# Group-normalised sign convolution, then patch-FFT gated depthwise block, both residual

A Trainium2 kernel in raw Bass, and a series of changes to it. Each change is traced through the code, then its result is given.

The kernel walks 32 images of 64 channels by 112 by 112, each as 14 strips of eight rows, with one program per engine ordered only by semaphores. `X[C:128]` holds the input image and `X[0:C]` the result of the first residual; the input is normalised into fp16 high and low parts in `S`, and the Tensor engine convolves `S` with the signs in `csign`. For the second block each strip is normalised into `xn`, transposed, taken through the patch basis, `w_in`, the filter and the inverse basis into the ring buffer `h`, and then through the depthwise taps, the gelu gate and `w_out`. While image b is in the second block, the Scalar, Vector, Tensor and Pool engines gather the statistics of image b + 1 (`statx`, `ngmx`, `varx`, `rstdx`) and normalise it. All matmul results share the eight PSUM banks of `PS`, whose reuse is ordered by counts such as `act_h`, `dve_hf`, `pe_xT` and `act_xT`.

## The reference

~~~python
import numpy as np
import jax
import jax.numpy as jnp
def _softmax(x, axis=-1):
    return jax.nn.softmax(x, axis=axis)
def _gelu(x):
    return jax.nn.gelu(x, approximate=True)
def _silu(x):
    return jax.nn.silu(x)
def _sigmoid(x):
    return jax.nn.sigmoid(x)
def _layernorm(x, axis=-1, eps=1e-5):
    m = jnp.mean(x, axis=axis, keepdims=True)
    v = jnp.var(x, axis=axis, keepdims=True)
    return (x - m) / jnp.sqrt(v + eps)
def _scatter_add(tgt, idx, src, axis=0):
    return tgt.at[idx].add(src)
def _segment_sum(src, seg, n):
    return jax.ops.segment_sum(src, seg, n)
kernel_name = 'mk_conv_preact_d2_conv_nchw64_3ab5a7'
def setup_inputs(seed: int = 0):
    np.random.seed(seed)
    _w = jnp.asarray
    def _rec_inputs():
        import jax
        import jax.numpy as jnp
        _gk = jax.random.key(seed)
        x = -0.0002091 + 1 * jax.random.normal(jax.random.fold_in(_gk, 1), (32, 64, 112, 112), jnp.float32)
        return x
    x = _rec_inputs()
    def _L0_conv_setup():
        import jax, jax.numpy as jnp
        import numpy as np
        STRIDE = 1
        PADDING = 1
        key = jax.random.key(seed)
        k1, k2 = jax.random.split(key)
        inp = jax.random.normal(k1, (32, 64, 112, 112), dtype=jnp.float32)
        fan_out = 64 * 3 * 3
        weight = jax.random.normal(k2, (64, 64, 3, 3), dtype=jnp.float32) * jnp.sqrt(2.0 / fan_out)
        alpha = jnp.ones((64, 1, 1, 1), dtype=jnp.float32)
        return {'input': inp, 'weight': weight, 'alpha': alpha}
    _L0_conv_all = _L0_conv_setup()
    _L0_conv_in = {k: v for k, v in _L0_conv_all.items() if k in ('weight', 'alpha', )}
    del _L0_conv_all
    def _L1_conv_setup():
        import jax, jax.numpy as jnp
        from jax import lax
        import numpy as np
        B, DIM, HF, H, W, P = (4, 64, 128, 256, 256, 8)
        key = jax.random.key(seed)
        k0, k1, k2, k3, k4 = jax.random.split(key, 5)
        C2 = 2 * HF
        x = jax.random.normal(k0, (B, DIM, H, W), dtype=jnp.float32)
        w_in = jax.random.normal(k1, (C2, DIM), dtype=jnp.float32) * 0.05
        w_dw = jax.random.normal(k2, (C2, 1, 3, 3), dtype=jnp.float32) * 0.1
        fft_filt = 1.0 + 0.1 * jax.random.normal(k3, (C2, 1, 1, P, P // 2 + 1), dtype=jnp.float32)
        w_out = jax.random.normal(k4, (DIM, HF), dtype=jnp.float32) * 0.05
        return {'x': x, 'w_in': w_in, 'w_dw': w_dw, 'fft_filt': fft_filt, 'w_out': w_out}
    _L1_conv_all = _L1_conv_setup()
    _L1_conv_in = {k: v for k, v in _L1_conv_all.items() if k in ('w_in', 'w_dw', 'fft_filt', 'w_out', )}
    del _L1_conv_all
    return {
        "x": x,
        "L0_conv_weight": _L0_conv_in["weight"],
        "L0_conv_alpha": _L0_conv_in["alpha"],
        "L1_conv_w_in": _L1_conv_in["w_in"],
        "L1_conv_w_dw": _L1_conv_in["w_dw"],
        "L1_conv_fft_filt": _L1_conv_in["fft_filt"],
        "L1_conv_w_out": _L1_conv_in["w_out"],
    }
def reference(x, L0_conv_weight, L0_conv_alpha, L1_conv_w_in, L1_conv_w_dw, L1_conv_fft_filt, L1_conv_w_out):
    import jax
    import jax.numpy as jnp
    def _L0_conv_ref(input, weight, alpha):
        import jax, jax.numpy as jnp
        import numpy as np
        STRIDE = 1
        PADDING = 1
        sign = jnp.where(weight >= 0, 1.0, -1.0).astype(weight.dtype)
        binary_weight = sign * alpha
        bw = jax.lax.stop_gradient(binary_weight - weight) + weight
        out = jax.lax.conv_general_dilated(input, bw, window_strides=(STRIDE, STRIDE), padding=((PADDING, PADDING), (PADDING, PADDING)), dimension_numbers=('NCHW', 'OIHW', 'NCHW'))
        return out
    def _L1_conv_ref(x, w_in, w_dw, fft_filt, w_out):
        import jax, jax.numpy as jnp
        from jax import lax
        import numpy as np
        B, DIM, HF, H, W, P = (4, 64, 128, 256, 256, 8)
        h = jnp.einsum('oc,bchw->bohw', w_in, x)
        b, c, hh, ww = h.shape
        hp = h.reshape(b, c, hh // P, P, ww // P, P).transpose(0, 1, 2, 4, 3, 5)
        f = jnp.fft.rfft2(hp.astype(jnp.float32)) * fft_filt
        hp = jnp.fft.irfft2(f, s=(P, P))
        h = hp.transpose(0, 1, 2, 4, 3, 5).reshape(b, c, hh, ww)
        h = lax.conv_general_dilated(h, w_dw, (1, 1), 'SAME', feature_group_count=c, dimension_numbers=('NCHW', 'OIHW', 'NCHW'))
        x1, x2 = jnp.split(h, 2, axis=1)
        g = jax.nn.gelu(x1, approximate=False) * x2
        return jnp.einsum('oc,bchw->bohw', w_out, g)
    def _gn(v, G=32, eps=1e-5):
        B_, C_, H_, W_ = v.shape
        g = v.reshape(B_, G, C_ // G, H_, W_)
        m = jnp.mean(g, axis=(2, 3, 4), keepdims=True)
        s = jnp.var(g, axis=(2, 3, 4), keepdims=True)
        return ((g - m) / jnp.sqrt(s + eps)).reshape(v.shape)
    def _ln_c(v, eps=1e-6):
        m = jnp.mean(v, axis=1, keepdims=True)
        s = jnp.var(v, axis=1, keepdims=True)
        return (v - m) / jnp.sqrt(s + eps)
    def _ln_t(v, eps=1e-5):
        m = jnp.mean(v, axis=-1, keepdims=True)
        s = jnp.var(v, axis=-1, keepdims=True)
        return (v - m) / jnp.sqrt(s + eps)
    def _to_tokens(v):
        B_, C_, H_, W_ = v.shape
        return v.reshape(B_, C_, H_ * W_).transpose(0, 2, 1)
    def _from_tokens(t, like):
        B_, C_, H_, W_ = like.shape
        return t.transpose(0, 2, 1).reshape(B_, C_, H_, W_)
    x = x + _L0_conv_ref(_gn(x), L0_conv_weight, L0_conv_alpha)
    x = x + _L1_conv_ref(_gn(x), L1_conv_w_in, L1_conv_w_dw, L1_conv_fft_filt, L1_conv_w_out)
    return x
_drawn_inputs = setup_inputs
def setup_inputs(seed=0):
    import zlib
    import numpy as np
    out = dict(_drawn_inputs(seed))
    spreads = {'L0_conv_alpha': (1.0, 0.2)}
    factors = {'L1_conv_w_in': 8.0, 'L1_conv_w_dw': 8.0, 'L1_conv_fft_filt': 8.0, 'L1_conv_w_out': 8.0}
    for name, (base, spread) in spreads.items():
        noise = np.random.default_rng([zlib.crc32(name.encode()), seed]).standard_normal(out[name].shape)
        drawn = base * np.exp(spread * noise) if base else spread * noise
        out[name] = jnp.asarray(drawn.astype(out[name].dtype))
    for name, factor in factors.items():
        out[name] = (out[name] * factor).astype(out[name].dtype)
    return out
~~~

## The kernel

This version passes the check below.

~~~python
import numpy as np
import concourse.bass as bass
from concourse import mybir
from contextlib import ExitStack
F32 = mybir.dt.float32
F16 = mybir.dt.float16
ACT = mybir.ActivationFunctionType
ALU = mybir.AluOpType
AX = mybir.AxisListType
P = 8
C = 64
C2 = 256
HC = 128
ROWS = P
BW = 2 * P
BPX = P * BW
GN_EPS = 1e-5
RING_STRIPS = 7
PE_TAPS = [(0, 0), (0, -1), (0, 1)]
DVE_TAPS = [(-1, -1), (-1, 0), (-1, 1), (1, -1), (1, 0), (1, 1)]
def patch_basis():
    r, s = np.meshgrid(np.arange(P), np.arange(P), indexing="ij")
    columns, picks = [], []
    for k2 in range(P // 2 + 1):
        edge = k2 in (0, P // 2)
        for k1 in range(P // 2 + 1 if edge else P):
            angle = 2 * np.pi * (k1 * r + k2 * s) / P
            mirror = (-k1) % P if edge else k1
            for wave in (np.cos(angle), np.sin(angle)):
                norm = np.sqrt((wave ** 2).sum())
                if norm > 1e-6:
                    columns.append((wave / norm).reshape(-1))
                    picks.append((k1 * (P // 2 + 1) + k2, mirror * (P // 2 + 1) + k2))
    basis = np.stack(columns, axis=1)
    assert basis.shape == (P * P, P * P) and np.allclose(basis.T @ basis, np.eye(P * P))
    return basis, picks
def shape_constants():
    basis, picks = patch_basis()
    px = [(r * BW + patch * P + s) for patch in range(2) for r in range(P) for s in range(P)]
    forward = np.zeros((BPX, BPX))
    pick = np.zeros((P * (P // 2 + 1), BPX))
    for patch in range(2):
        at = px[patch * P * P:(patch + 1) * P * P]
        forward[np.ix_(at, range(patch * P * P, (patch + 1) * P * P))] = basis
        for f, (a, b) in enumerate(picks):
            pick[a, patch * P * P + f] += 0.5
            pick[b, patch * P * P + f] += 0.5
    pair = np.kron(np.eye(HC // 2), np.full((2, 2), 0.5))
    return {"forward": forward, "inverse": forward.T, "pick": pick, "pair": pair, "identity": np.eye(HC)}
def build(nc, x, conv_w, alpha, w_in, w_dw, filt, w_out, forward, inverse, pick, pair, identity, out):
    B, _, H, W = x.shape
    STRIPS = H // ROWS
    NBLK = W // BW
    NPX = ROWS * W
    TILE = NPX // 2
    PITCH = W + 2
    RING = RING_STRIPS * ROWS
    NF = P * (P // 2 + 1)
    IMG = H * W
    ctx = ExitStack()
    with ctx:
        def sb(name, shape, dt=F32):
            return ctx.enter_context(nc.sbuf_tensor(name, shape, dt))
        def sem(name):
            return ctx.enter_context(nc.semaphore(name))
        c_fwd = sb("c_fwd", [BPX, BPX])
        c_inv = sb("c_inv", [BPX, BPX])
        c_pick = sb("c_pick", [NF, BPX])
        c_pair = sb("c_pair", [128, 128])
        c_id = sb("c_id", [128, 128])
        alpha_sb = sb("alpha_sb", [128, 1])
        win_sb = sb("win_sb", [C, C2])
        wdw_sb = sb("wdw_sb", [HC, 2, 9])
        filt_sb = sb("filt_sb", [NF, C2])
        wout_sb = sb("wout_sb", [HC, C])
        craw = sb("craw", [128, 9, C])
        cge = sb("cge", [128, 9, C])
        csign = sb("csign", [128, 4, 3, 128], F16)
        mult = sb("mult", [BPX, C2])
        diag = sb("diag", [HC, 2, len(PE_TAPS), HC])
        X = sb("X", [128, H, W])
        S = sb("S", [128, H + 2, PITCH], F16)
        n32 = sb("n32", [128, 2, ROWS, W])
        junk = sb("junk", [128, NPX])
        sums = sb("sums", [128, 2, STRIPS])
        statx = sb("statx", [128, 2])
        ngmx = sb("ngmx", [128, 1])
        varx = sb("varx", [128, 1])
        vex = sb("vex", [128, 1])
        rstdx = sb("rstdx", [128, 1])
        nbx = sb("nbx", [128, 1])
        bn = sb("bn", [C, 2 * STRIPS, 6])
        mv = sb("mv", [128, 2])
        dev = sb("dev", [128, 1])
        m_half = sb("m_half", [128, 1])
        spread = sb("spread", [128, 1])
        gm1 = sb("gm1", [128, 1])
        ve1 = sb("ve1", [128, 1])
        rstd1 = sb("rstd1", [128, 1])
        nb1 = sb("nb1", [128, 1])
        xn = sb("xn", [128, NBLK, ROWS, BW])
        xT = sb("xT", [BPX, NBLK, C])
        xf = sb("xf", [C, NBLK, BPX])
        hf = sb("hf", [BPX, NBLK, C2])
        h = sb("h", [HC, 2, RING, PITCH])
        gel = sb("gel", [HC, NPX])
        g = sb("g", [HC, NPX])
        o = sb("o", [C, 2, NPX])
        PS = ctx.enter_context(nc.psum_tensor("PS", [128, 8, 512], F32))
        bank = [PS[:, i, :] for i in range(8)]
        def banks(a, n, m=128):
            return PS[0:m, a:a + 2, :].rearrange("p a b -> p (a b)")[:, 0:n]
        dma_const = sem("dma_const")
        dma_conv = sem("dma_conv")
        dma_x = sem("dma_x")
        dma_out = [sem("dma_out0"), sem("dma_out1")]
        pool_zero = sem("pool_zero")
        pool_lo = sem("pool_lo")
        pool_rstdx = sem("pool_rstdx")
        pool_rstd1 = sem("pool_rstd1")
        dve_prep = sem("dve_prep")
        dve_csign = sem("dve_csign")
        dve_sq = sem("dve_sq")
        pe_mult = sem("pe_mult")
        pe_statx = sem("pe_statx")
        pe_stat1 = sem("pe_stat1")
        pe_conv = sem("pe_conv")
        pe_xT = sem("pe_xT")
        pe_xf = sem("pe_xf")
        pe_hf = sem("pe_hf")
        pe_h = sem("pe_h")
        pe_dwA = sem("pe_dwA")
        pe_dwB = sem("pe_dwB")
        pe_out = sem("pe_out")
        act_sum = sem("act_sum")
        act_statx = sem("act_statx")
        act_n32 = sem("act_n32")
        act_hi = sem("act_hi")
        act_xn = sem("act_xn")
        act_xT = sem("act_xT")
        act_xf = sem("act_xf")
        act_h = sem("act_h")
        act_gel = sem("act_gel")
        dve_statx = sem("dve_statx")
        dve_conv = sem("dve_conv")
        dve_bn = sem("dve_bn")
        dve_stat1 = sem("dve_stat1")
        dve_tap = sem("dve_tap")
        dve_hf = sem("dve_hf")
        dve_g = sem("dve_g")
        dve_o = sem("dve_o")
        N_CONST = 10
        def tap_pieces(s, dy):
            rows = [i for i in range(ROWS) if 0 <= s * ROWS + i + dy < H]
            cuts = [i for i in rows[1:] if (s * ROWS + i + dy) % RING == 0]
            if len(rows) == ROWS and not cuts:
                return [(0, ROWS)]
            edges = sorted({rows[0], rows[-1] + 1, *cuts, *([ROWS // 2] if rows[0] < ROWS // 2 < rows[-1] + 1 else [])})
            return list(zip(edges[:-1], edges[1:]))
        TAP_OPS = [sum(len(tap_pieces(s, dy)) for dy, _ in DVE_TAPS) for s in range(STRIPS)]
        TAPS_IMG = 2 * sum(TAP_OPS)
        def tap_base(s, half):
            return 2 * sum(TAP_OPS[:s]) + (TAP_OPS[s] if half else 0)
        SUM_STEPS = {2 + j // 4: [] for j in range(STRIPS)}
        for j in range(STRIPS):
            SUM_STEPS[2 + j // 4].append(j)
        SQ_STEPS = {6: [], 7: [], 8: []}
        for j in range(STRIPS):
            SQ_STEPS[6 + j // 5].append(j)
        NORM_STEPS = {9: [], 10: [], 11: [], 12: [], 13: []}
        for j in range(STRIPS):
            NORM_STEPS[9 + j // 3].append(j)
        MEAN_STEP, VAR_STEP = 5, 8
        STEPS = STRIPS + 3
        block = ctx.enter_context(nc.Block())
        @block.sync
        def _(sp):
            for dst, src in ((c_fwd, forward), (c_inv, inverse), (c_pick, pick), (c_pair, pair), (c_id, identity),
                             (win_sb, w_in), (filt_sb, filt), (wout_sb, w_out)):
                sp.dma_start(dst[:], src).then_inc(dma_const, 16)
            sp.dma_start(wdw_sb[:], w_dw.rearrange("(a c) t -> c a t", a=2)).then_inc(dma_const, 16)
            sp.dma_start(alpha_sb[0:C], alpha).then_inc(dma_const, 16)
            sp.dma_start(X[C:128].rearrange("p a b -> p (a b)"), x[0].rearrange("c a b -> c (a b)")).then_inc(dma_x, 16)
            sp.dma_start(craw[0:C], conv_w).then_inc(dma_conv, 16)
            sp.dma_start(craw[C:128], conv_w).then_inc(dma_conv, 16)
            sp.dma_start(alpha_sb[C:128], alpha).then_inc(dma_conv, 16)
            def image(b, more):
                if more:
                    sp.wait_ge(dve_conv, b * 2 * STRIPS + 2 * STRIPS)
                    sp.dma_start(X[C:128].rearrange("p a b -> p (a b)"),
                                 x[b + 1].rearrange("c a b -> c (a b)")).then_inc(dma_x, 16)
                for s in range(STRIPS):
                    sp.wait_ge(dve_o, b * STRIPS + s + 1)
                    sp.dma_start(out[b, :, s * ROWS:(s + 1) * ROWS, :].rearrange("c a b -> c (a b)"),
                                 o[:, s % 2, :]).then_inc(dma_out[s % 2], 16)
            with sp.Fori(0, B - 1) as b:
                image(b, True)
            image(B - 1, False)
            sp.wait_ge(dma_out[0], B * 16 * ((STRIPS + 1) // 2))
            sp.wait_ge(dma_out[1], B * 16 * (STRIPS // 2))
        @block.gpsimd
        def _(pool):
            nc.gpsimd.memset(S[:], 0.0).then_inc(pool_zero, 1)
            nc.gpsimd.memset(h[:], 0.0).then_inc(pool_zero, 1)
            nc.gpsimd.memset(statx[:], 0.0).then_inc(pool_zero, 1)
            nc.gpsimd.memset(xn[:], 0.0).then_inc(pool_zero, 1)
            nc.gpsimd.memset(spread[:], 0.0).then_inc(pool_zero, 1)
            nc.gpsimd.memset(csign[:], 0.0).then_inc(pool_zero, 1)
            nc.gpsimd.memset(m_half[:], -0.5).then_inc(pool_zero, 1)
            pool.wait_ge(pool_zero, 7)
            def rstd_x(b):
                pool.wait_ge(dve_statx, b * 4 + 3)
                nc.gpsimd.tensor_tensor(rstdx[:], vex[:], m_half[:], ALU.pow).then_inc(pool_rstdx, 1)
            def rstd_1(b):
                pool.wait_ge(dve_stat1, b * 6 + 5)
                nc.gpsimd.tensor_tensor(rstd1[:], ve1[:], m_half[:], ALU.pow).then_inc(pool_rstd1, 1)
            def low_parts(b):
                for j in range(STRIPS):
                    pool.wait_ge(act_hi, b * STRIPS + j + 1)
                    rows = S[C:128, 1 + j * ROWS:1 + (j + 1) * ROWS, 1:1 + W]
                    nc.gpsimd.tensor_tensor(rows, n32[C:128, j % 2], rows, ALU.subtract).then_inc(pool_lo, 1)
            rstd_x(0)
            low_parts(0)
            with pool.Fori(0, B - 1) as b:
                rstd_1(b)
                rstd_x(b + 1)
                low_parts(b + 1)
            rstd_1(B - 1)
        @block.scalar
        def _(act):
            def sum_strip(b, j):
                if j == 0:
                    act.wait_ge(dma_x, b * 16 + 16)
                nc.scalar.activation(junk[C:128], X[C:128, j * ROWS:(j + 1) * ROWS, :].rearrange("p a b -> p (a b)"),
                                     ACT.Copy, accum_out=sums[C:128, 0, j:j + 1]).then_inc(act_sum, 1)
                act.wait_ge(act_sum, b * 2 * STRIPS + j + 1)
            def square_strip(b, j):
                if j == 0:
                    act.wait_ge(act_statx, b * 2 + 1)
                nc.scalar.activation(junk[C:128], X[C:128, j * ROWS:(j + 1) * ROWS, :].rearrange("p a b -> p (a b)"),
                                     ACT.Square, bias=ngmx[C:128], accum_out=sums[C:128, 1, j:j + 1]).then_inc(act_sum, 1)
                act.wait_ge(act_sum, b * 2 * STRIPS + STRIPS + j + 1)
            def mean_to_sbuf(b):
                act.wait_ge(pe_statx, b * 2 + 1)
                nc.scalar.mul(ngmx[:], bank[5][:, 0:1], -1.0 / IMG).then_inc(act_statx, 1)
            def variance_to_sbuf(b):
                act.wait_ge(pe_statx, b * 2 + 2)
                nc.scalar.mul(varx[:], bank[5][:, 0:1], 1.0 / IMG).then_inc(act_statx, 1)
            def normalise_strip(b, j):
                if j == 0:
                    act.wait_ge(dve_statx, b * 4 + 4)
                if j >= 2:
                    act.wait_ge(pool_lo, b * STRIPS + j - 1)
                elif j < 2:
                    act.wait_ge(pool_lo, b * STRIPS + j)
                nc.scalar.activation(n32[C:128, j % 2], X[C:128, j * ROWS:(j + 1) * ROWS, :], ACT.Identity,
                                     bias=nbx[C:128], scale=rstdx[C:128]).then_inc(act_n32, 1)
                act.wait_ge(act_n32, b * STRIPS + j + 1)
                nc.scalar.activation(S[0:C, 1 + j * ROWS:1 + (j + 1) * ROWS, 1:1 + W], n32[C:128, j % 2], ACT.Copy)
                nc.scalar.activation(S[C:128, 1 + j * ROWS:1 + (j + 1) * ROWS, 1:1 + W], n32[C:128, j % 2],
                                     ACT.Copy).then_inc(act_hi, 1)
            def image(b, more):
                for t in range(STEPS):
                    n, i, s = t, t - 1, t - 2
                    if n == 0:
                        act.wait_ge(dve_stat1, b * 6 + 6)
                        def normalise_x1(m):
                            if m >= 1:
                                act.wait_ge(pe_xT, b * STRIPS + m)
                            nc.scalar.activation(xn[0:C].rearrange("p k r c -> p r k c"),
                                                 X[0:C, m * ROWS:(m + 1) * ROWS, :].rearrange("p r (k c) -> p r k c", c=BW),
                                                 ACT.Identity, bias=nb1[0:C], scale=rstd1[0:C]).then_inc(act_xn, 1)
                        normalise_x1(0)
                    if 0 <= i < STRIPS:
                        ring = (i * ROWS) % RING
                        for half in range(2):
                            act.wait_ge(pe_h, b * 2 * STRIPS + 2 * i + half + 1)
                            if half == 0:
                                if i >= RING_STRIPS - 1:
                                    act.wait_ge(dve_tap, b * TAPS_IMG + tap_base(i - RING_STRIPS + 2, 0))
                                else:
                                    act.wait_ge(dve_tap, b * TAPS_IMG)
                            nc.scalar.activation(
                                h[:, half, ring:ring + ROWS, 1:1 + W].rearrange("p r (k c) -> p k r c", c=BW),
                                banks(4 + 2 * half, NBLK * BPX).rearrange("p (k r c) -> p k r c", k=NBLK, r=ROWS),
                                ACT.Copy).then_inc(act_h, 1)
                    if n < STRIPS:
                        act.wait_ge(pe_xT, b * STRIPS + n + 1)
                        if n >= 1:
                            act.wait_ge(pe_xf, b * STRIPS + n)
                        nc.scalar.activation(xT[:].rearrange("p k c -> p (k c)"), bank[4][:, 0:NBLK * C],
                                             ACT.Copy).then_inc(act_xT, 1)
                    if more and t == MEAN_STEP + 1:
                        mean_to_sbuf(b + 1)
                    if more and t == VAR_STEP + 1:
                        variance_to_sbuf(b + 1)
                    if n < STRIPS:
                        act.wait_ge(pe_xf, b * STRIPS + n + 1)
                        if n >= 1:
                            act.wait_ge(pe_hf, b * 2 * STRIPS + 2 * n)
                        nc.scalar.activation(xf[:].rearrange("p k f -> p (k f)"), banks(4, NBLK * BPX, C),
                                             ACT.Copy).then_inc(act_xf, 1)
                        if n + 1 < STRIPS:
                            normalise_x1(n + 1)
                    if 0 <= s < STRIPS:
                        act.wait_ge(dve_tap, b * TAPS_IMG + tap_base(s, 1))
                        act.wait_ge(dve_g, b * STRIPS + s)
                        nc.scalar.activation(gel[:].rearrange("p (a b) -> p a b", a=2), PS[:, 0:2, 0:TILE],
                                             ACT.Gelu).then_inc(act_gel, 1)
                    if more:
                        for j in SUM_STEPS.get(t, ()):
                            sum_strip(b + 1, j)
                        for j in SQ_STEPS.get(t, ()):
                            square_strip(b + 1, j)
                        for j in NORM_STEPS.get(t, ()):
                            normalise_strip(b + 1, j)
            for j in range(STRIPS):
                sum_strip(0, j)
            mean_to_sbuf(0)
            for j in range(STRIPS):
                square_strip(0, j)
            variance_to_sbuf(0)
            act.wait_ge(pool_zero, 1)
            for j in range(STRIPS):
                normalise_strip(0, j)
            with act.Fori(0, B - 1) as b:
                image(b, True)
            image(B - 1, False)
        @block.vector
        def _(dve):
            dve.wait_ge(dma_conv, 48)
            nc.vector.tensor_scalar(cge[:], craw[:], 0.0, 2.0, ALU.is_ge, ALU.mult).then_inc(dve_sq, 1)
            dve.wait_ge(dve_sq, 1)
            dve.wait_ge(pool_zero, 6)
            for d in range(4):
                for odd in range(2):
                    ky = d - odd
                    if 0 <= ky < 3:
                        nc.vector.tensor_scalar(csign[:, d, :, odd * C:(odd + 1) * C], cge[:, 3 * ky:3 * ky + 3, :],
                                                1.0, None, ALU.subtract).then_inc(dve_csign, 1)
            dve.wait_ge(dma_const, 16 * N_CONST)
            for half in range(2):
                for k, (dy, dx) in enumerate(PE_TAPS):
                    at = (dy + 1) * 3 + dx + 1
                    nc.vector.tensor_scalar(diag[:, half, k, :], c_id[:], wdw_sb[:, half, at:at + 1], None,
                                            ALU.mult).then_inc(dve_prep, 1)
            dve.wait_ge(pe_mult, 1)
            nc.vector.tensor_copy(mult[:], bank[7][:, 0:C2]).then_inc(dve_prep, 1)
            def sum_statx(b):
                dve.wait_ge(act_sum, b * 2 * STRIPS + STRIPS)
                nc.vector.reduce_sum(statx[C:128, 0:1], sums[C:128, 0, :], axis=AX.X).then_inc(dve_statx, 1)
            def square_statx(b):
                dve.wait_ge(act_sum, b * 2 * STRIPS + 2 * STRIPS)
                nc.vector.reduce_sum(statx[C:128, 1:2], sums[C:128, 1, :], axis=AX.X).then_inc(dve_statx, 1)
            def scale_statx(b):
                dve.wait_ge(act_statx, b * 2 + 2)
                nc.vector.tensor_scalar(vex[:], varx[:], GN_EPS, None, ALU.add).then_inc(dve_statx, 1)
                dve.wait_ge(pool_rstdx, b + 1)
                nc.vector.tensor_tensor(nbx[:], ngmx[:], rstdx[:], ALU.mult).then_inc(dve_statx, 1)
            def taps(b, s, half, which):
                base = b * TAPS_IMG + tap_base(s, half)
                k = 0
                for n, (dy, dx) in enumerate(DVE_TAPS):
                    at = (dy + 1) * 3 + dx + 1
                    for i0, i1 in tap_pieces(s, dy):
                        k += 1
                        if n not in which:
                            continue
                        if k > 1:
                            dve.wait_ge(dve_tap, base + k - 1)
                        elif half == 0:
                            dve.wait_ge(pe_dwA, b * STRIPS + s + 1)
                        else:
                            dve.wait_ge(pe_dwB, b * STRIPS + s + 1)
                        if dy == 1 and dx == -1:
                            dve.wait_ge(act_h, b * 2 * STRIPS + 2 * min(s + 1, STRIPS - 1) + half + 1)
                        row = (s * ROWS + i0 + dy) % RING
                        src = h[:, half, row:row + i1 - i0, 1 + dx:1 + dx + W]
                        if i1 - i0 == ROWS:
                            acc = PS[:, 2 * half:2 * half + 2, 0:TILE].rearrange("p a (r c) -> p a r c", c=W)
                            src = src.rearrange("p (a r) c -> p a r c", a=2)
                        else:
                            q = i0 // (ROWS // 2)
                            acc = bank[2 * half + q][:, (i0 - q * (ROWS // 2)) * W:(i1 - q * (ROWS // 2)) * W]
                            acc = acc.rearrange("p (r c) -> p r c", c=W)
                        nc.vector.scalar_tensor_tensor(out=acc, in0=src, scalar=wdw_sb[:, half, at:at + 1], in1=acc,
                                                       op0=ALU.mult, op1=ALU.add).then_inc(dve_tap, 1)
            def image(b, more):
                for j in range(STRIPS):
                    dve.wait_ge(pe_conv, b * STRIPS + j + 1)
                    if j == 0:
                        dve.wait_ge(act_xn, b * STRIPS)
                    for odd in range(2):
                        rows = slice(j * ROWS + odd, (j + 1) * ROWS, 2)
                        nc.vector.scalar_tensor_tensor(
                            out=X[0:C, rows, :],
                            in0=bank[4 + j % 4][odd * C:(odd + 1) * C, 0:TILE].rearrange("p (r c) -> p r c", c=W),
                            scalar=alpha_sb[odd * C:(odd + 1) * C], in1=X[C:128, rows, :],
                            op0=ALU.mult, op1=ALU.add).then_inc(dve_conv, 1)
                    dve.wait_ge(dve_conv, b * 2 * STRIPS + 2 * j + 2)
                    for k in range(2):
                        first = j * ROWS + k * ROWS // 2
                        nc.vector.bn_stats(bn[:, 2 * j + k, :],
                                           X[0:C, first:first + ROWS // 2, :].rearrange("p a b -> p (a b)")).then_inc(dve_bn, 1)
                dve.wait_ge(dve_bn, b * 2 * STRIPS + 2 * STRIPS)
                nc.vector.memset(mv[C:128], 0.0)
                nc.vector.bn_aggr(mv[0:C], bn[:].rearrange("p a b -> p (a b)")).then_inc(dve_stat1, 1)
                dve.wait_ge(pe_stat1, b * 2 + 1)
                dve.wait_ge(dve_stat1, b * 6 + 1)
                nc.vector.tensor_tensor(dev[:], mv[:, 0:1], bank[5][:, 0:1], ALU.subtract).then_inc(dve_stat1, 1)
                nc.vector.tensor_copy(gm1[:], bank[5][:, 0:1]).then_inc(dve_stat1, 1)
                dve.wait_ge(dve_stat1, b * 6 + 3)
                nc.vector.scalar_tensor_tensor(out=spread[0:C], in0=dev[0:C], scalar=dev[0:C], in1=mv[0:C, 1:2],
                                               op0=ALU.mult, op1=ALU.add).then_inc(dve_stat1, 1)
                dve.wait_ge(pe_stat1, b * 2 + 2)
                nc.vector.tensor_scalar(ve1[:], bank[6][:, 0:1], GN_EPS, None, ALU.add).then_inc(dve_stat1, 1)
                dve.wait_ge(pool_rstd1, b + 1)
                nc.vector.scalar_tensor_tensor(out=nb1[:], in0=gm1[:], scalar=-1.0, in1=rstd1[:],
                                               op0=ALU.mult, op1=ALU.mult).then_inc(dve_stat1, 1)
                for t in range(STEPS):
                    n, s, w = t, t - 2, t - 3
                    if 0 <= s < STRIPS:
                        taps(b, s, 0, range(0, 6))
                    if 0 <= w < STRIPS:
                        dve.wait_ge(pe_out, b * STRIPS + w + 1)
                        if w >= 2:
                            dve.wait_ge(dma_out[w % 2], b * 16 * (STRIPS // 2) + 16 * (w // 2))
                        else:
                            dve.wait_ge(dma_out[w % 2], b * 16 * (STRIPS // 2))
                        nc.vector.tensor_tensor(
                            o[:, w % 2, :].rearrange("p (a b) -> p a b", a=2), PS[0:C, 6:8, 0:TILE],
                            X[0:C, w * ROWS:(w + 1) * ROWS, :].rearrange("p (a r) c -> p a (r c)", a=2),
                            ALU.add).then_inc(dve_o, 1)
                    if 0 <= s < STRIPS:
                        taps(b, s, 1, range(0, 3))
                    if n < STRIPS:
                        dve.wait_ge(pe_h, b * 2 * STRIPS + 2 * n)
                        for part, (at, k0, k1) in enumerate(((6, 0, 4), (4, 4, NBLK))):
                            dve.wait_ge(pe_hf, b * 2 * STRIPS + 2 * n + part + 1)
                            nc.vector.tensor_tensor(
                                hf[:, k0:k1, :], banks(at, (k1 - k0) * C2).rearrange("p (k c) -> p k c", c=C2),
                                mult[:].unsqueeze(1).broadcast_to([BPX, k1 - k0, C2]), ALU.mult).then_inc(dve_hf, 1)
                    if 0 <= s < STRIPS:
                        taps(b, s, 1, range(3, 6))
                        dve.wait_ge(dve_tap, b * TAPS_IMG + tap_base(s + 1, 0))
                        dve.wait_ge(act_gel, b * STRIPS + s + 1)
                        dve.wait_ge(pe_out, b * STRIPS + s)
                        nc.vector.tensor_tensor(g[:].rearrange("p (a b) -> p a b", a=2),
                                                gel[:].rearrange("p (a b) -> p a b", a=2), PS[:, 2:4, 0:TILE],
                                                ALU.mult).then_inc(dve_g, 1)
                    if more and t == MEAN_STEP:
                        sum_statx(b + 1)
                    if more and t == VAR_STEP:
                        square_statx(b + 1)
                    if more and t == VAR_STEP + 1:
                        scale_statx(b + 1)
            dve.wait_ge(pool_zero, 6)
            sum_statx(0)
            square_statx(0)
            scale_statx(0)
            with dve.Fori(0, B - 1) as b:
                image(b, True)
            image(B - 1, False)
        @block.tensor
        def _(pe):
            def mean_x(b):
                pe.wait_ge(dve_statx, b * 4 + 1)
                nc.tensor.matmul(bank[5][:, 0:1], c_pair[:], statx[:, 0:1], start=True, stop=True).then_inc(pe_statx, 1)
            def variance_x(b):
                pe.wait_ge(dve_statx, b * 4 + 2)
                nc.tensor.matmul(bank[5][:, 0:1], c_pair[:], statx[:, 1:2], start=True, stop=True).then_inc(pe_statx, 1)
            pe.wait_ge(dma_const, 16 * N_CONST)
            nc.tensor.matmul(bank[7][:, 0:C2], c_pick[:], filt_sb[:], start=True, stop=True).then_inc(pe_mult, 1)
            pe.wait_ge(pool_zero, 6)
            mean_x(0)
            pe.wait_ge(act_statx, 1)
            variance_x(0)
            pe.wait_ge(dve_prep, 2 * len(PE_TAPS) + 1)
            pe.wait_ge(dve_csign, 6)
            pe.wait_ge(act_statx, 2)
            def depthwise(b, s, half):
                row = (s * ROWS) % RING
                for q in range(2):
                    for k, (dy, dx) in enumerate(PE_TAPS):
                        r0 = row + q * ROWS // 2
                        last = nc.tensor.matmul(bank[2 * half + q][:, 0:TILE], diag[:, half, k, :],
                                                h[:, half, r0:r0 + ROWS // 2, 1 + dx:1 + dx + W],
                                                start=(k == 0), stop=(k == len(PE_TAPS) - 1))
                last.then_inc(pe_dwA if half == 0 else pe_dwB, 1)
            def image(b, more):
                pe.wait_ge(pool_lo, b * STRIPS + STRIPS)
                pe.wait_ge(dve_o, b * STRIPS)
                for j in range(STRIPS):
                    if j >= 4:
                        pe.wait_ge(dve_conv, b * 2 * STRIPS + 2 * (j - 3))
                    for d in range(4):
                        for kx in range(3):
                            first = j * ROWS + d
                            last = nc.tensor.matmul(bank[4 + j % 4][:, 0:TILE], csign[:, d, kx, :],
                                                    S[:, first:first + ROWS - 1:2, kx:kx + W],
                                                    start=(d == 0 and kx == 0), stop=(d == 3 and kx == 2))
                    last.then_inc(pe_conv, 1)
                pe.wait_ge(dve_stat1, b * 6 + 1)
                nc.tensor.matmul(bank[5][:, 0:1], c_pair[:], mv[:, 0:1], start=True, stop=True).then_inc(pe_stat1, 1)
                pe.wait_ge(dve_stat1, b * 6 + 4)
                nc.tensor.matmul(bank[6][:, 0:1], c_pair[:], spread[:], start=True, stop=True).then_inc(pe_stat1, 1)
                pe.wait_ge(dve_stat1, b * 6 + 6)
                for t in range(STEPS):
                    n, i, s, w = t, t - 1, t - 2, t - 3
                    if 0 <= s < STRIPS:
                        pe.wait_ge(act_h, b * 2 * STRIPS + 2 * s + 2)
                        pe.wait_ge(act_gel, b * STRIPS + s)
                        depthwise(b, s, 0)
                    if 0 <= i < STRIPS:
                        pe.wait_ge(dve_hf, b * 2 * STRIPS + 2 * i + 2)
                        for half in range(2):
                            for k in range(NBLK):
                                last = nc.tensor.matmul(banks(4 + 2 * half, NBLK * BPX)[:, k * BPX:(k + 1) * BPX],
                                                        hf[:, k, half * HC:(half + 1) * HC], c_inv[:],
                                                        start=True, stop=True)
                            last.then_inc(pe_h, 1)
                    if n < STRIPS:
                        if i >= 0:
                            pe.wait_ge(act_h, b * 2 * STRIPS + 2 * i + 1)
                        if more and t == MEAN_STEP + 1:
                            mean_x(b + 1)
                        if more and t == VAR_STEP + 1:
                            variance_x(b + 1)
                        pe.wait_ge(act_xn, b * STRIPS + n + 1)
                        nc.tensor.transpose(bank[4][:, (NBLK - 1) * C:(NBLK + 1) * C],
                                            xn[:, NBLK - 1].rearrange("p r c -> p (r c)"), c_id[:])
                        for k in range(NBLK - 1):
                            last = nc.tensor.transpose(bank[4][:, k * C:(k + 1) * C],
                                                       xn[0:C, k].rearrange("p r c -> p (r c)"), c_id[0:C, 0:C])
                        last.then_inc(pe_xT, 1)
                    if 0 <= w < STRIPS:
                        pe.wait_ge(dve_g, b * STRIPS + w + 1)
                        if i < STRIPS:
                            pe.wait_ge(act_h, b * 2 * STRIPS + 2 * i + 2)
                        if w >= 1:
                            pe.wait_ge(dve_o, b * STRIPS + w)
                        for q in range(2):
                            last = nc.tensor.matmul(bank[6 + q][0:C, 0:TILE], wout_sb[:], g[:, q * TILE:(q + 1) * TILE],
                                                    start=True, stop=True)
                        last.then_inc(pe_out, 1)
                    if n < STRIPS:
                        pe.wait_ge(act_xT, b * STRIPS + n + 1)
                        if more and t in (MEAN_STEP + 1, VAR_STEP + 1):
                            pe.wait_ge(act_statx, (b + 1) * 2 + (1 if t == MEAN_STEP + 1 else 2))
                        if i >= 0:
                            pe.wait_ge(act_h, b * 2 * STRIPS + 2 * i + 1)
                        for k in range(NBLK):
                            last = nc.tensor.matmul(banks(4, NBLK * BPX, C)[:, k * BPX:(k + 1) * BPX], xT[:, k, :],
                                                    c_fwd[:], start=True, stop=True)
                        last.then_inc(pe_xf, 1)
                    if 0 <= s < STRIPS:
                        pe.wait_ge(dve_g, b * STRIPS + s)
                        depthwise(b, s, 1)
                    if n < STRIPS:
                        pe.wait_ge(act_xf, b * STRIPS + n + 1)
                        if 0 <= w:
                            pe.wait_ge(dve_o, b * STRIPS + w + 1)
                        if i >= 0:
                            pe.wait_ge(act_h, b * 2 * STRIPS + 2 * i + 2)
                        for at, k0, k1 in ((6, 0, 4), (4, 4, NBLK)):
                            for k in range(k0, k1):
                                last = nc.tensor.matmul(banks(at, (k1 - k0) * C2)[:, (k - k0) * C2:(k - k0 + 1) * C2],
                                                        xf[:, k, :], win_sb[:], start=True, stop=True)
                            last.then_inc(pe_hf, 1)
            with pe.Fori(0, B - 1) as b:
                image(b, True)
            image(B - 1, False)
def kernel(x, L0_conv_weight, L0_conv_alpha, L1_conv_w_in, L1_conv_w_dw, L1_conv_fft_filt, L1_conv_w_out):
    import concourse.bacc as bacc
    from concourse.bass_utils import run_bass_kernel_spmd
    nc = bacc.Bacc("TRN2", target_bir_lowering=False, num_devices=1)
    arrays = {
        "x": np.ascontiguousarray(x),
        "conv_w": np.ascontiguousarray(np.transpose(np.asarray(L0_conv_weight), (1, 2, 3, 0))).reshape(C, 9, C),
        "alpha": np.ascontiguousarray(L0_conv_alpha).reshape(C, 1),
        "w_in": np.ascontiguousarray(np.transpose(np.asarray(L1_conv_w_in))),
        "w_dw": np.ascontiguousarray(L1_conv_w_dw).reshape(C2, 9),
        "filt": np.ascontiguousarray(np.transpose(np.asarray(L1_conv_fft_filt).reshape(C2, P * (P // 2 + 1)))),
        "w_out": np.ascontiguousarray(np.transpose(np.asarray(L1_conv_w_out))),
    }
    for name, a in shape_constants().items():
        arrays[name] = np.ascontiguousarray(a, dtype=np.float32)
    aps = {name: nc.dram_tensor(f"in_{name}", a.shape, F32, kind="ExternalInput").ap() for name, a in arrays.items()}
    out = nc.dram_tensor("out_x", arrays["x"].shape, F32, kind="ExternalOutput").ap()
    build(nc, *aps.values(), out)
    ran = run_bass_kernel_spmd(nc, [{f"in_{name}": a for name, a in arrays.items()}], core_ids=[0])
    return ran.results[0]["out_x"]
~~~

## The check

Each version is built for the chip and then run in the instruction-level simulator with its race detector on. The run must end, and the outputs must be finite and agree with the reference within bounds. A version can fail by a data race (a PSUM bank conflict among them), a semaphore race, a deadlock, NaN or inf, wrong values, a read of memory that it has not written, or a refusal by the build. The simulator fills memory that was never written with NaN and refuses most reads of bytes that still belong to an earlier tile.

## Change 1, to the kernel above

~~~diff
--- before.py
+++ after.py
@@ -98,7 +98,7 @@
         ve1 = sb("ve1", [128, 1])
         rstd1 = sb("rstd1", [128, 1])
         nb1 = sb("nb1", [128, 1])
-        xn = sb("xn", [128, NBLK, ROWS, BW])
+        xn = sb("xn", [C, NBLK, ROWS, BW])
         xT = sb("xT", [BPX, NBLK, C])
         xf = sb("xf", [C, NBLK, BPX])
         hf = sb("hf", [BPX, NBLK, C2])
@@ -203,7 +203,7 @@
             nc.gpsimd.memset(S[:], 0.0).then_inc(pool_zero, 1)
             nc.gpsimd.memset(h[:], 0.0).then_inc(pool_zero, 1)
             nc.gpsimd.memset(statx[:], 0.0).then_inc(pool_zero, 1)
-            nc.gpsimd.memset(xn[:], 0.0).then_inc(pool_zero, 1)
+            nc.gpsimd.memset(mv[:], 0.0).then_inc(pool_zero, 1)
             nc.gpsimd.memset(spread[:], 0.0).then_inc(pool_zero, 1)
             nc.gpsimd.memset(csign[:], 0.0).then_inc(pool_zero, 1)
             nc.gpsimd.memset(m_half[:], -0.5).then_inc(pool_zero, 1)
@@ -403,7 +403,7 @@
                         nc.vector.bn_stats(bn[:, 2 * j + k, :],
                                            X[0:C, first:first + ROWS // 2, :].rearrange("p a b -> p (a b)")).then_inc(dve_bn, 1)
                 dve.wait_ge(dve_bn, b * 2 * STRIPS + 2 * STRIPS)
-                nc.vector.memset(mv[C:128], 0.0)
+                dve.wait_ge(pool_zero, 6)
                 nc.vector.bn_aggr(mv[0:C], bn[:].rearrange("p a b -> p (a b)")).then_inc(dve_stat1, 1)
                 dve.wait_ge(pe_stat1, b * 2 + 1)
                 dve.wait_ge(dve_stat1, b * 6 + 1)
@@ -527,11 +527,10 @@
                         if more and t == VAR_STEP + 1:
                             variance_x(b + 1)
                         pe.wait_ge(act_xn, b * STRIPS + n + 1)
-                        nc.tensor.transpose(bank[4][:, (NBLK - 1) * C:(NBLK + 1) * C],
-                                            xn[:, NBLK - 1].rearrange("p r c -> p (r c)"), c_id[:])
-                        for k in range(NBLK - 1):
+                        pe.wait_ge(dma_const, 16 * N_CONST)
+                        for k in range(NBLK):
                             last = nc.tensor.transpose(bank[4][:, k * C:(k + 1) * C],
-                                                       xn[0:C, k].rearrange("p r c -> p (r c)"), c_id[0:C, 0:C])
+                                                       xn[:, k].rearrange("p r c -> p (r c)"), c_id[0:C, 0:C])
                         last.then_inc(pe_xT, 1)
                     if 0 <= w < STRIPS:
                         pe.wait_ge(dve_g, b * STRIPS + w + 1)
~~~

The change cuts `xn` to 64 partitions, makes every transpose a 64-row one, and replaces the vector memset of `mv[C:128]` in each image by one Pool memset of `mv` with a `pool_zero` wait. Two things are to be checked: whether the seven transposes write every column of `bank[4]` that the `xT` copy reads, and whether `mv[C:128]` holds ordered zeros whenever it is read.

`for k in range(NBLK)` runs seven times. Each transpose takes `xn[:, k]`, 64 partitions by 128 pixels, against `c_id[0:C, 0:C]` and writes 128 partitions by 64 columns at `k * C`. Together they cover columns 0 to 447, which is what the `xT` copy reads as `bank[4][:, 0:NBLK * C]`. Its `pe_xT` wait counts the last transpose, and matmuls complete in program order, so all seven have landed. `normalise_x1` fills all 64 partitions of `xn`, so `xn` needs no memset.

The memset of `mv` stands fourth of seven on Pool. Each Pool core works its queue in order and an instruction completes only when all eight cores are done, so `pool_zero` at 6 includes it. The Vector engine waits for 6 before `bn_aggr` and before `dev` reads 128 partitions. The Tensor engine waits for 6 before `mean_x(0)`, and for `bn_aggr` through `dve_stat1` before the `c_pair` matmul. The later writer, `bn_aggr`, names `mv[0:C]`, so the zeros above it stay for every image.

Verdict: it passes the check.

Result: the version passed the check.

## Change 2, on top of change 1

~~~diff
--- before.py
+++ after.py
@@ -242,10 +242,10 @@
                 act.wait_ge(act_sum, b * 2 * STRIPS + STRIPS + j + 1)
             def mean_to_sbuf(b):
                 act.wait_ge(pe_statx, b * 2 + 1)
-                nc.scalar.mul(ngmx[:], bank[5][:, 0:1], -1.0 / IMG).then_inc(act_statx, 1)
+                nc.scalar.mul(ngmx[:], bank[4][:, 448:449], -1.0 / IMG).then_inc(act_statx, 1)
             def variance_to_sbuf(b):
                 act.wait_ge(pe_statx, b * 2 + 2)
-                nc.scalar.mul(varx[:], bank[5][:, 0:1], 1.0 / IMG).then_inc(act_statx, 1)
+                nc.scalar.mul(varx[:], bank[4][:, 448:449], 1.0 / IMG).then_inc(act_statx, 1)
             def normalise_strip(b, j):
                 if j == 0:
                     act.wait_ge(dve_statx, b * 4 + 4)
@@ -267,7 +267,7 @@
                         def normalise_x1(m):
                             if m >= 1:
                                 act.wait_ge(pe_xT, b * STRIPS + m)
-                            nc.scalar.activation(xn[0:C].rearrange("p k r c -> p r k c"),
+                            nc.scalar.activation(xn[:].rearrange("p k r c -> p r k c"),
                                                  X[0:C, m * ROWS:(m + 1) * ROWS, :].rearrange("p r (k c) -> p r k c", c=BW),
                                                  ACT.Identity, bias=nb1[0:C], scale=rstd1[0:C]).then_inc(act_xn, 1)
                         normalise_x1(0)
@@ -465,10 +465,10 @@
         def _(pe):
             def mean_x(b):
                 pe.wait_ge(dve_statx, b * 4 + 1)
-                nc.tensor.matmul(bank[5][:, 0:1], c_pair[:], statx[:, 0:1], start=True, stop=True).then_inc(pe_statx, 1)
+                nc.tensor.matmul(bank[4][:, 448:449], c_pair[:], statx[:, 0:1], start=True, stop=True).then_inc(pe_statx, 1)
             def variance_x(b):
                 pe.wait_ge(dve_statx, b * 4 + 2)
-                nc.tensor.matmul(bank[5][:, 0:1], c_pair[:], statx[:, 1:2], start=True, stop=True).then_inc(pe_statx, 1)
+                nc.tensor.matmul(bank[4][:, 448:449], c_pair[:], statx[:, 1:2], start=True, stop=True).then_inc(pe_statx, 1)
             pe.wait_ge(dma_const, 16 * N_CONST)
             nc.tensor.matmul(bank[7][:, 0:C2], c_pick[:], filt_sb[:], start=True, stop=True).then_inc(pe_mult, 1)
             pe.wait_ge(pool_zero, 6)
~~~

The change moves the results of `mean_x` and `variance_x` from column 0 of `bank[5]` to column 448 of `bank[4]`, and writes `xn[0:C]` as `xn[:]`. Two things are to be checked: whether column 448 keeps its value through the transposes and matmuls until the Scalar engine reads it, and whether Tensor writes and Scalar reads of `bank[4]` are ordered by semaphores.

At `t` = 6 the Tensor queue runs `mean_x(b + 1)` into column 448, then seven transposes of 64 columns into columns 0 to 447. A transpose may clear written-bits over the bank, but bytes it does not write keep their data. The `wout_sb` matmuls that follow use banks 6 and 7. The next writers of column 448 are the `c_fwd` matmuls over `banks(4, NBLK * BPX, C)`, and they stand behind the wait for `act_statx` at `(b + 1) * 2 + 1`, the increment of `mean_to_sbuf(b + 1)`. At `t` = 9 `variance_x` follows the same lines with `+ 2`.

Before `mean_x` the Tensor engine waits for `act_h` at `2 * i + 1` in the image, the Scalar engine's copy out of banks 4 and 5. The `xT` copy waits for `pe_xT` on the last transpose; matmuls complete in program order, so that count covers `mean_x` too. The Tensor engine writes bank 4 again only after `act_xT` and `act_statx`. In the prologue, waits for `act_statx` at 1 and 2 separate the results. `xn[:]` names the same 64 partitions.

Verdict: it passes the check.

Result: the version passed the check.

## Change 3, on top of change 2

~~~diff
--- before.py
+++ after.py
@@ -532,6 +532,10 @@
                             last = nc.tensor.transpose(bank[4][:, k * C:(k + 1) * C],
                                                        xn[:, k].rearrange("p r c -> p (r c)"), c_id[0:C, 0:C])
                         last.then_inc(pe_xT, 1)
+                        if more and t == MEAN_STEP + 1:
+                            mean_x(b + 1)
+                        if more and t == VAR_STEP + 1:
+                            variance_x(b + 1)
                     if 0 <= w < STRIPS:
                         pe.wait_ge(dve_g, b * STRIPS + w + 1)
                         if i < STRIPS:
~~~

The change adds calls of `mean_x(b + 1)` and `variance_x(b + 1)` after the transposes, keeping the calls before them. Two things are to be checked: whether the `pe_statx` counts awaited in `mean_to_sbuf` and `variance_to_sbuf` match the increments made for each image, and whether no matmul writes `bank[4][:, 448:449]` while the Scalar engine may be reading it.

The prologue leaves `pe_statx` at 2. In image 0 the two calls of `mean_x(1)` at `t` = 6 bring it to 4, and the two of `variance_x(1)` at `t` = 9 to 6. `mean_to_sbuf(1)` awaits 3 and `variance_to_sbuf(1)` awaits 4, a count that the second `mean_x` already gives. Four increments per image stand against two awaited, so the counts no longer name their matmuls.

`pe_xT` sits on the last transpose and releases the `xT` copy, which reads columns 0 to 447 of `bank[4]` in 128 partitions. The second `mean_x` stands behind that transpose. Its wait, `dve_statx` at 5, was met by the first call, so it goes on to write column 448 of the same bank in 128 partitions. `pe_xT` does not cover it, and the Scalar engine waits for `pe_statx` only after the copy.

The columns are disjoint, but the Trainium skill ("PSUM — Partial Sum Buffer") states that two engines on one bank and quadrant collide whichever bytes they touch. The copy in image 0 races with this matmul, before the wrong counts matter.

Verdict: it fails with a data race.

Result: the version failed with a data race.

~~~text
PsumBankConflict: PSUM bank conflict (core 0): Activation READ(PS) and the earlier PE WRITE(PS) both use PSUM bank 4, partitions 0-31, and nothing orders them: the earlier instruction is PE instruction #452 and engine Activation is only synchronized with PE instructions through #451. Two engines may not access one 2048-byte PSUM bank within the same 32-partition quadrant at the same time, reads included and whether or not their bytes overlap (here partitions 0-127 on PE and 0-127 on Activation): the bank is one single-ported RAM per partition and the hardware does not arbitrate. On trn2 the NEFF runs to completion and NRT reports TRAINIUM_NC_ERROR_TYPE_PSUM_COLLISION (NRT_EXEC_COMPLETED_WITH_ERR, code 1004), a colliding read can return corrupted data and a colliding Activation or DVE write is mostly dropped; measured for every pairing of a PE write, an Activation read or write and a DVE read or write in one block, clean across quadrants and across banks. Order the two with a semaphore wait, or put them on different banks. (neuron-cc's scheduler fences such pairs, in a pass concourse does not run; Tile serializes the accesses to each PSUM bank.)
[cut]
~~~

## Change 4, on top of change 2

~~~diff
--- before.py
+++ after.py
@@ -403,7 +403,7 @@
                         nc.vector.bn_stats(bn[:, 2 * j + k, :],
                                            X[0:C, first:first + ROWS // 2, :].rearrange("p a b -> p (a b)")).then_inc(dve_bn, 1)
                 dve.wait_ge(dve_bn, b * 2 * STRIPS + 2 * STRIPS)
-                dve.wait_ge(pool_zero, 6)
+                nc.vector.memset(mv[C:128], 0.0)
                 nc.vector.bn_aggr(mv[0:C], bn[:].rearrange("p a b -> p (a b)")).then_inc(dve_stat1, 1)
                 dve.wait_ge(pe_stat1, b * 2 + 1)
                 dve.wait_ge(dve_stat1, b * 6 + 1)
~~~

The change replaces the `pool_zero` wait before `bn_aggr` with a vector memset of `mv[C:128]` in each image, keeping the Pool memset of `mv`. Two things are to be checked: whether the Pool memset of `mv` is ordered before the Vector engine's first write of `mv`, and whether the vector memset, which has no increment, is ordered against every read of `mv[C:128]`.

Pool's memset of `mv` is the fourth of seven `pool_zero` increments. The Vector engine waits for `pool_zero` at 6 before writing `csign` and again before `sum_statx(0)`, both ahead of `image`. Each Pool core works in order and an instruction completes when all eight cores are done, so 6 includes `mv`. The Pool write is finished before the Vector memset touches the same bytes.

In the Vector queue the memset of `mv[C:128]` stands directly before `bn_aggr`. It starts in quadrant 2 and `bn_aggr` writes from quadrant 0. The Trainium skill ("VectorE: DVE Perf Modes") states that an instruction whose output starts in another quadrant than the last output into the same memory starts only when every earlier Vector instruction has finished. The increment of `bn_aggr` therefore covers the memset.

Both readers of the upper half, the `c_pair` matmul and `dev`, wait for `dve_stat1` at `b * 6 + 1`, that increment. Before the next image's memset, the Vector engine has waited for `pe_stat1` at `b * 2 + 1`, after the matmul's read, and for `dve_stat1` at `b * 6 + 3`, after `dev`. Every read finds zeros.

Verdict: it passes the check.

Result: the version passed the check.
